# A change to a kernel

A Trainium2 kernel in raw Bass. Each change is traced through the code before it is run; then its result is given, and at the end why.

## The inputs

From the reference program:

~~~python
kernel_name = 'mk_adj_resnorm_d2_adj_r2_a782b7'
_drawn_inputs = setup_inputs
def setup_inputs(seed: int=0):
    np.random.seed(seed)
    _w = jnp.asarray
    def _rec_inputs():
        import jax
        import jax.numpy as jnp
        _gk = jax.random.key(seed)
        x = -0.0002928 + 1 * jax.random.normal(jax.random.fold_in(_gk, 1), (2048, 512), jnp.float32)
        _a = jax.random.bernoulli(jax.random.fold_in(_gk, 2), 0.00390625, (2048, 2048))
        _af = _a.astype(jnp.float32)
        adj = _af
        return (x, adj)
    x, adj = _rec_inputs()
    def _L0_gnn_setup():
        import jax, jax.numpy as jnp
        import numpy as np
        N = 2048
        D_IN = 512
        H = 16
        DH = D_IN // H
        ALPHA = 0.2
        MASK_VAL = -65500.0
        key = jax.random.key(seed)
        ks = jax.random.split(key, 7)
        x = jax.random.normal(ks[0], (N, D_IN), dtype=jnp.float32)
        adj = jax.random.randint(ks[1], (N, N), 0, 2).astype(jnp.float32)
        s = 1.0 / np.sqrt(D_IN)
        W_seq = jax.random.normal(ks[2], (D_IN, D_IN), dtype=jnp.float32) * s
        a1 = jax.random.normal(ks[3], (DH,), dtype=jnp.float32) / np.sqrt(DH)
        a2 = jax.random.normal(ks[4], (DH,), dtype=jnp.float32) / np.sqrt(DH)
        W_out = jax.random.normal(ks[5], (D_IN, D_IN), dtype=jnp.float32) * s
        b_out = jax.random.normal(ks[6], (D_IN,), dtype=jnp.float32) * 0.01
        return {'x': x, 'adj': adj, 'W_seq': W_seq, 'a1': a1, 'a2': a2, 'W_out': W_out, 'b_out': b_out}
    _L0_gnn_all = _L0_gnn_setup()
    _L0_gnn_in = {k: v for k, v in _L0_gnn_all.items() if k in ('W_seq', 'a1', 'a2', 'W_out', 'b_out')}
    del _L0_gnn_all
    def _L1_gnn_setup():
        import jax, jax.numpy as jnp
        import numpy as np
        N = 4096
        D = 512
        def adjacent_mat(adj):
            adj = adj + jnp.eye(adj.shape[0], dtype=adj.dtype)
            deg = jnp.sum(adj, axis=1)
            dinv = jnp.where(deg > 0, deg ** (-0.5), 0.0).astype(adj.dtype)
            return dinv[:, None] * adj * dinv[None, :]
        key = jax.random.key(seed)
        k1, k2 = jax.random.split(key)
        x = jax.random.normal(k1, (N, D), dtype=jnp.float32)
        Coefficient2 = 1e-08 * jnp.ones((N, N), dtype=jnp.float32)
        A = jax.random.uniform(k2, (N, N), dtype=jnp.float32)
        return {'x': x, 'Coefficient2': Coefficient2, 'A': A}
    _L1_gnn_all = _L1_gnn_setup()
    _L1_gnn_in = {k: v for k, v in _L1_gnn_all.items() if k in ()}
    del _L1_gnn_all
    return {'x': x, 'adj': adj, 'L0_gnn_W_seq': _L0_gnn_in['W_seq'], 'L0_gnn_a1': _L0_gnn_in['a1'], 'L0_gnn_a2': _L0_gnn_in['a2'], 'L0_gnn_W_out': _L0_gnn_in['W_out'], 'L0_gnn_b_out': _L0_gnn_in['b_out']}
def setup_inputs(seed=0):
    import zlib
    import numpy as np
    out = dict(_drawn_inputs(seed))
    spreads = {}
    factors = {}
    for name, (base, spread) in spreads.items():
        noise = np.random.default_rng([zlib.crc32(name.encode()), seed]).standard_normal(out[name].shape)
        drawn = base * np.exp(spread * noise) if base else spread * noise
        out[name] = jnp.asarray(drawn.astype(out[name].dtype))
    for name, factor in factors.items():
        out[name] = (out[name] * factor).astype(out[name].dtype)
    return out
~~~

## The kernel

This version passes the check below. Parts that the changes do not touch are left out, as marked.

~~~python
import concourse.bass as bass
from concourse import mybir
from contextlib import ExitStack
N, D, H = 2048, 512, 16
P = 128
NB = N // P
KB = D // P
DH = D // H
C = DH + 1
CH = 512
IPB = 4
NG = NB // IPB
VC = 2 * C
GC = 2 * VC
# ... lines 15 to 21 stand in the diff
VSCALE = 64.0
EPS = 1e-5
ALPHA = 0.2
fp32 = mybir.dt.float32
fp16 = mybir.dt.float16
fp8 = mybir.dt.float8e4
fp8w = mybir.dt.float8e5
u8 = mybir.dt.uint8
i8 = mybir.dt.int8
u32 = mybir.dt.uint32
ALU = mybir.AluOpType
ACT = mybir.ActivationFunctionType
AX = mybir.AxisListType
# ... lines 35 to 47 stand in the diff
UNITS = [(4 * R + i, c) for R, c in QUADS for i in range(4)]
NU = len(UNITS)
KEPT = 3 * NB // 4
S_AT = 5
def build(nc, x, x_turned, adj_turned, w_seq, a1, a2, w_out, b_out, out):
    ctx = ExitStack()
    with ctx:
        def sb(name, shape, dt):
            return ctx.enter_context(nc.sbuf_tensor(name, shape, dt))
        def sem(name):
            return ctx.enter_context(nc.semaphore(name))
        K = 1024
        NST = 4
        adjT = sb("adjT", [P, NB, N], u8)
        S8 = sb("S8", [P, NB, N], u8)
        big = sb("big", [P, 64 * K], u8)
        seq = sb("seq", [P, NB, H, C], fp32)
        rows = sb("rows", [P, 2, N], fp32)
        vals = sb("vals", [P, 2, NB, 3 * VC], fp16)
        Rl = sb("Rl", [P, NB, C], fp32)
        Nm = sb("Nm", [P, NB, C], fp32)
        Wt = sb("Wt", [P, NB, 2, C], fp32)
        up = sb("up", [P, NB, H], fp32)
        bcol = sb("bcol", [P, NB, H], fp32)
        negb = sb("negb", [P, NB, H], fp32)
# ... lines 73 to 94 left out
        fill = spare[:, 0:N // 2].bitcast(u8).rearrange("p (c n) -> p c n", c=NG)
        sums16 = spare[:, N // 2:N // 2 + CH]
        wab = spare[:, N:N + 256].bitcast(fp32).rearrange("p (k n) -> p k n", k=KB)
        a12 = spare[:, N + 256:N + 384].bitcast(fp32).rearrange("p (s n) -> p s n", s=2)
        xT = seq[:, :, :, :].rearrange("p b h c -> p b (h c)")[:, :, 0:D].rearrange("p b (k i) -> p b k i", k=KB)
        W = rows[:, 1, :].rearrange("p (k n) -> p k n", k=KB)
        wtmp = big[:, 32 * K:48 * K].bitcast(fp32).rearrange("p (s k n) -> p s k n", s=2, k=KB)
        abrow = big[:, 48 * K:50 * K].bitcast(fp32)
# ... lines 103 to 105 left out
        WO = big[:, 32 * K:40 * K].bitcast(fp32).rearrange("p (k n) -> p k n", k=KB)
        bias = big[:, 40 * K:42 * K].bitcast(fp32)
        rf = rows[:, :, :].rearrange("p s n -> p (s n)")
# ... lines 109 to 112 left out
        hT = vf[:, 0:1024].rearrange("p (s k n) -> p s k n", s=2, k=KB)
# ... lines 114 to 117 left out
        psum = ctx.enter_context(nc.psum_tensor("pb", [P, 8, CH], fp32))
        pb = [psum[:, k, :] for k in range(8)]
        def sums(k, part):
            return psum[:, NG * k:NG * (k + 1), :].rearrange("p b (i w) -> p (b i) w", i=IPB)[:, :, part * C:(part + 1) * C]
        a_dram = nc.dram_tensor("a_rows", (H, N), fp32, kind="Internal").ap()
        w_in = [sem(f"w_in{k}") for k in range(KB)]
# ... lines 124 to 133 left out
        seq_ok = sem("seq_ok")
        ab_mm = sem("ab_mm")
        ab_ok = sem("ab_ok")
        near_ok = sem("near_ok")
        sums_mm = sem("sums_mm")
        sums_ok = sem("sums_ok")
        fill_mm = sem("fill_mm")
        fill_ok = sem("fill_ok")
        near_full = sem("near_full")
        kept_ok = sem("kept_ok")
        s_turned = sem("s_turned")
        s_ok = sem("s_ok")
        abrow_mm = sem("abrow_mm")
        abrow_ok = sem("abrow_ok")
        arow_out = sem("arow_out")
        prep = sem("prep")
        bmax_p = sem("bmax_p")
        top_turned = sem("top_turned")
        top_ok = sem("top_ok")
        top_mm = sem("top_mm")
        bmax_ok = sem("bmax_ok")
        e_in = sem("e_in")
        e_ok = sem("e_ok")
        scal_ok = sem("scal_ok")
        rows_in = [sem(f"rows_in{k}") for k in range(2)]
        act_masked = sem("act_masked")
        dve_cmp = sem("dve_cmp")
        masked = sem("masked")
        built = sem("built")
        weighted_ok = sem("weighted_ok")
        high_ok = sem("high_ok")
        rest_ok = sem("rest_ok")
        vals_ok = sem("vals_ok")
        group_done = sem("group_done")
        low_ok = sem("low_ok")
        low_read = sem("low_read")
        scaled_ok = sem("scaled_ok")
        banks_read = sem("banks_read")
        recip_ok = sem("recip_ok")
        hid_ok = sem("hid_ok")
        last_sums = sem("last_sums")
        last_recip = sem("last_recip")
        last_ok = sem("last_ok")
        deg_mm = sem("deg_mm")
        deg_sum = sem("deg_sum")
        deg_r = sem("deg_r")
        deg_ok = sem("deg_ok")
        wo_in = sem("wo_in")
        h_turned = sem("h_turned")
        hT_ok = sem("hT_ok")
        o_mm = sem("o_mm")
        xres_in = [sem(f"xres_in{k}") for k in range(2)]
        t_ok = sem("t_ok")
        ex_ok = sem("ex_ok")
        less1 = sem("less1")
        elu_ok = sem("elu_ok")
# ... lines 190 to 206 left out
        block = ctx.enter_context(nc.Block())
        near_v = adj_turned.rearrange("(b p) n -> b p n", p=P)
        x_v = x.rearrange("(b p) n -> b p n", p=P)
        out_v = out.rearrange("(b p) n -> b p n", p=P)
        def times_a(engine, s, done):
            engine.tensor_tensor(wtmp[:, s, :, :].rearrange("p k (h d) -> p (k h) d", d=DH),
                                 W.rearrange("p k (h d) -> p (k h) d", d=DH),
                                 a12[:, s, :].unsqueeze(1).broadcast_to((P, KB * H, DH)),
                                 ALU.mult).then_inc(done, 1)
        def bank_of(n):
            return (2 * n + 4) % 8
        @block.sync
        def _(sp):
            def load_x(q):
                b0, b1 = XCUTS[q], XCUTS[q + 1]
                sp.dma_start(xT[:, b0:b1, :, :].rearrange("p b k i -> p b (k i)"), x_turned[:, b0:b1, :])\
                  .then_inc(x_in[q], 16)
            load_x(0)
            for k in range(KB):
                sp.dma_start(W[:, k, :], w_seq[k * P:(k + 1) * P, :]).then_inc(w_in[k], 16)
            sp.dma_start(a12[:, 0, :], a1.rearrange("(o d) -> o d", o=1).broadcast_to((P, DH))).then_inc(a12_in, 16)
            sp.dma_start(a12[:, 1, :], a2.rearrange("(o d) -> o d", o=1).broadcast_to((P, DH))).then_inc(a12_in, 16)
            for q in range(1, len(XCUTS) - 1):
                load_x(q)
            for b in range(NB):
# ... lines 232 to 246 stand in the diff
                sp.dma_start(rows[:, 1, at], a_dram[1:2, at].broadcast_to((P, N // RQ))).then_inc(rows_in[1], 16)
            with sp.Fori(0, (H - 2) // 2) as hp:
                for k in range(2):
                    h = hp * 2 + k
                    sp.wait_ge(masked, hp * (2 * NB) + NB * (k + 1))
                    for q in range(RQ):
                        at = slice(q * (N // RQ), (q + 1) * (N // RQ))
                        if q:
                            sp.wait_ge(rows_in[k], hp * (16 * RQ) + 16 * (RQ + q))
                        sp.dma_start(rows[:, k, at], a_dram[bass.ds(h + 2, 1), at].broadcast_to((P, N // RQ)))\
                          .then_inc(rows_in[k], 16)
            sp.wait_ge(group_done, NG * H)
            sp.dma_start(WO, w_out.rearrange("(k p) n -> p k n", p=P)).then_inc(wo_in, 16)
            sp.dma_start(bias, b_out.rearrange("(o d) -> o d", o=1).broadcast_to((P, D))).then_inc(bias_in, 16)
            sp.wait_ge(group_done, NG * (H + 1))
            for b in range(NB):
                if b >= 2:
                    sp.wait_ge(elu_ok, b - 1)
                sp.dma_start(xres[:, b % 2, :], x_v[b]).then_inc(xres_in[b % 2], 16)
            for b in range(NB):
                sp.wait_ge(o_ok, b + 1)
                sp.dma_start(out_v[b], o_sb[:, b % 2, :]).then_inc(out_done[b % 2], 16)
            for k in range(2):
                sp.wait_ge(out_done[k], 16 * NB // 2)
        @block.gpsimd
        def _(pool):
            pool.memset(ident[:, :], 0.0).then_inc(consts, 1)
            pool.memset(chalf[:, :], -0.5).then_inc(consts, 1)
            pool.memset(ones16[:, :], 1.0).then_inc(consts, 1)
            pool.memset(ones8[:, :], 56.0).then_inc(consts, 1)
            pool.wait_ge(consts, 1)
            pool.affine_select(out=ident[:, :], in_=ident[:, :], compare_op=ALU.not_equal, fill=1.0,
                               base=0, pattern=[[-1, P]], channel_multiplier=1).then_inc(consts, 1)
            for k in range(KB):
                pool.wait_ge(w_in[k], 16)
            pool.wait_ge(a12_in, 32)
            times_a(pool, 0, wmul1)
            def first_values(before, j0, j1):
                n, nb = before, j1 - j0
                w, t, dst = Wt[:, j0:j1, 0, :], Wt[:, j0:j1, 1, :], vals[:, 0, j0:j1, :]
                for kind in (0, 1):
                    c0 = kind * C
                    pool.wait_ge(built, n)
                    pool.tensor_tensor(w, seq[:, j0:j1, 0, :], vv[:, kind, j0:j1, 0:1].broadcast_to((P, nb, C)),
# ... lines 291 to 303 left out
            for q in range(Q):
                j0, j1 = QCUTS[q], QCUTS[q + 1]
# ... lines 306 to 310 left out
            pool.sem_inc(vals_ok, 1)
# ... lines 312 to 326 left out
                pool.tensor_scalar(rstd[:, s:s + 1], mv[:, s, 1:2], 1.0, EPS, ALU.mult, ALU.add).then_inc(var_ok, 1)
                pool.wait_ge(var_ok, n + 1)
                pool.tensor_tensor(rstd[:, s:s + 1], rstd[:, s:s + 1], chalf[:, 0:1], ALU.pow).then_inc(rstd_ok, 1)
        @block.scalar
        def _(act):
            def near(b):
                act.wait_ge(adj_in[b % NST], 16 * (b // NST + 1))
                act.activation(adjT[:, b, :].bitcast(fp8), stage[:, b % NST, :], ACT.Copy, scale=ADJ1,
                               accum_out=rsum[:, b:b + 1], saturate=False).then_inc(near_ok, 1)
            def seq_out(b):
                act.wait_ge(seq_mm, b + 1)
                act.activation(seq[:, b, :, 0:DH], pb[SEQ_BANK[b]][:, :].rearrange("p (h d) -> p h d", h=H),
                               ACT.Copy).then_inc(seq_ok, 1)
            def compare(slot, t, h):
                act.activation(masks[:, slot, t, :].bitcast(i8), rows[:, 1 - slot, :], ACT.Sign,
                               bias=negb[:, t, bass.ds(h, 1)], scale=-1.0).then_inc(act_masked, 1)
            def late(k, heads):
                act.wait_ge(group_done, (heads + 1) * NG)
                act.wait_ge(low_read, heads)
                act.activation(Rl[:, :, :], sums(k, 2), ACT.Copy, scale=1.0 / VLOW).then_inc(low_ok, 1)
            def last_late(k, g):
                blocks = slice(IPB * g, IPB * (g + 1))
                act.wait_ge(group_done, H * NG + g + 1)
                act.activation(Rl[:, blocks, :], sums(k, 2)[:, blocks, :], ACT.Copy, scale=1.0 / VLOW).then_inc(low_ok, 1)
            for b in range(3):
# ... lines 352 to 359 stand in the diff
            near(5)
            seq_out(7)
            near(6)
            act.wait_ge(e_in, 1)
# ... lines 364 to 391 stand in the diff
                act.wait_ge(rows_in[(k + 1) % 2], next_rows)
                for t in range(NACT):
                    compare(k, t, h + 1)
            act.wait_ge(group_done, NG)
            head(0, 0, 16 * RQ)
            with act.Fori(0, H // 2 - 1) as hp:
                for k, h0 in ((1, 1), (0, 2)):
                    late(1 - k, hp * 2 + h0)
                    head(hp * 2 + h0, k, hp * (16 * RQ) + 16 * RQ * (1 + (h0 + 1) // 2))
            late(0, H - 1)
            act.wait_ge(low_read, H)
            for g in range(NG):
                last_late(1, g)
            def turn(b, count, k0, k1):
                act.wait_ge(h_turned, count)
                if b >= 2:
                    act.wait_ge(o_mm, b - 1)
                act.activation(hT[:, b % 2, k0:k1, :],
                               pb[b % 2][:, k0 * P:k1 * P].rearrange("p (k n) -> p k n", k=k1 - k0),
                               ACT.Copy).then_inc(hT_ok, 1)
            def expo(b):
                act.wait_ge(t_ok, b + 1)
                if b >= 2:
                    act.wait_ge(res_ok, b - 1)
# ... lines 416 to 421 left out
                act.activation(dst, t3[:, n % 2, :], ACT.Copy, scale=LOW).then_inc(part_ok, 1)
            for b in range(2):
                turn(b, b + 1, 0, EARLY)
            for b in range(2):
                turn(b, b + 3, EARLY, KB)
            for b in range(NB + 3):
                if b < NB:
                    expo(b)
                if b + 2 < NB:
                    turn(b + 2, b + 5, 0, KB)
                if 2 <= b < NB + 2:
                    z_high(b - 2)
                if b >= 3:
                    lowpart(b - 3, z16[:, b - 3, 1, :])
            def lowsum(n):
                act.wait_ge(p2_mm_low, n + 1)
                if n >= 2:
                    act.wait_ge(p2_sum, n - 1)
                act.activation(t2[:, n % 2, :], pb[bank_of(n) + 1][:, :], ACT.Copy, scale=1.0 / LOW)\
                   .then_inc(p2_low, 1)
            for b in range(NB):
                lowsum(b)
                lowpart(NB + b, r16[:, b, 1, :])
            for b in range(NB):
# ... lines 446 to 451 stand in the diff
            times_a(dve, 1, wmul)
            for s, product in ((1, wmul), (0, wmul1)):
                dve.wait_ge(product, 1)
                dve.tensor_reduce(wab[:, :, s * H:(s + 1) * H],
                                  wtmp[:, s, :, :].rearrange("p k (h d) -> p k h d", d=DH),
                                  axis=AX.X, op=ALU.add).then_inc(wab_ok, 1)
            dve.wait_ge(consts, 5)
            dve.tensor_copy(ident8[:, :], ident[:, :], saturate=False).then_inc(consts, 1)
            dve.tensor_scalar(ident_s[:, :], ident[:, :], S_SCALE, None, ALU.mult, saturate=False).then_inc(consts, 1)
            dve.tensor_copy(pick[:, :, :], ident[:, 0:P:2 * H].unsqueeze(2).broadcast_to((P, 4, P))).then_inc(consts, 1)
            dve.wait_ge(consts, 8)
            def maximum():
                ab_v = pb[AB_BANK][:, :].rearrange("p (m c s h) -> p c m s h", m=4, c=4, s=2)
                dve.wait_ge(ab_mm, 1)
                dve.tensor_copy(up[:, :, :].rearrange("p (c m) h -> p c m h", c=4), ab_v[:, :, :, 0, :]).then_inc(ab_ok, 1)
                dve.tensor_copy(bcol[:, :, :].rearrange("p (c m) h -> p c m h", c=4), ab_v[:, :, :, 1, :]).then_inc(ab_ok, 1)
                dve.wait_ge(ab_ok, 2)
                dve.tensor_reduce(bmaxp[:, :], bcol[:, :, :].rearrange("p b h -> p h b"), axis=AX.X,
                                  op=ALU.max).then_inc(bmax_p, 1)
                dve.tensor_scalar(negb[:, :, :], bcol[:, :, :], -1.0, None, ALU.mult).then_inc(prep, 1)
            def top_of():
                dve.wait_ge(top_turned, 1)
                dve.tensor_reduce(top[:, 0:1], pb[AB_BANK][0:H, 0:P], axis=AX.X, op=ALU.max).then_inc(top_ok, 1)
                dve.wait_ge(top_ok, 1)
                dve.tensor_scalar(top[:, 1:1 + H], ident[0:H, 0:H], top[:, 0:1], None, ALU.mult).then_inc(top_ok, 1)
            def less_max():
                dve.wait_ge(top_mm, 1)
                dve.tensor_copy(bmax[:, :], pb[AB_BANK][:, P:P + H]).then_inc(bmax_ok, 1)
                dve.wait_ge(bmax_ok, 1)
                bm = bmax[:, :].unsqueeze(1).broadcast_to((P, NB, H))
                dve.wait_ge(prep, 1)
                dve.tensor_tensor(bcol[:, :, :], bcol[:, :, :], bm, ALU.subtract).then_inc(prep, 1)
                dve.tensor_tensor(Wt[:, :, 0, 0:H], up[:, :, :], bm, ALU.add).then_inc(prep, 1)
                dve.wait_ge(prep, 3)
                dve.tensor_scalar(Wt[:, :, 0, 0:H], Wt[:, :, 0, 0:H], 0.0, None, ALU.max).then_inc(e_in, 1)
            def s_out(n):
                r, c = UNITS[n]
                at = slice(c * CH, (c + 1) * CH)
                dve.wait_ge(s_turned, n + 1)
                dve.tensor_tensor(S8[:, r, at].bitcast(fp8), pb[S_BANK + n % 4][:, :], adjT[:, r, at].bitcast(fp8),
                                  ALU.add, saturate=False).then_inc(s_ok, 1)
            def own_compare(slot, t, h):
                dve.tensor_scalar(masks[:, slot, t, :], rows[:, 1 - slot, :], negb[:, t, bass.ds(h, 1)],
                                  ONE8, ALU.is_gt, ALU.mult).then_inc(dve_cmp, 1)
            def cut(slot, t):
                m = masks[:, slot, t, :].bitcast(u32)
                dve.tensor_tensor(m, m, adjT[:, t, :].bitcast(u32), ALU.bitwise_and).then_inc(masked, 1)
            def s_outs(n0, n1):
                for n in range(n0, n1):
                    s_out(n)
            def whole_rows(t0, t1):
                for t in range(t0, t1):
                    own_compare(1, NACT0 + t, 0)
            def empties(c):
                dve.wait_ge(fill_mm, c + 1)
                dve.tensor_scalar(fill[:, c, :], pb[S_BANK + c][:, :], 0.0, ONE8, ALU.is_equal, ALU.mult)\
                   .then_inc(fill_ok, 1)
            def filled(c):
                at = slice(c * CH, (c + 1) * CH)
                a = adjT[:, :, at].bitcast(u32)
                dve.wait_ge(fill_ok, c + 1)
                dve.tensor_tensor(a, a, fill[:, c, :].bitcast(u32).unsqueeze(1).broadcast_to((P, NB, CH // 4)),
                                  ALU.bitwise_or).then_inc(near_full, 1)
            def first_cut(c):
                at = slice(c * CH, (c + 1) * CH)
                m = masks[:, 1, :, at].bitcast(u32)
                dve.wait_ge(near_full, c + 1)
# ... lines 519 to 552 stand in the diff
            row_sums = pb[AB_BANK][:, 0:NB].rearrange("p (m c) -> p c m", m=4)
            dve.tensor_tensor(deg[:, :].rearrange("p (c m) -> p c m", c=4), row_sums,
                              rsum[:, :].rearrange("p (c m) -> p c m", c=4), ALU.add).then_inc(deg_sum, 1)
            dve.tensor_scalar(full[:, :].rearrange("p (c m) -> p c m", c=4), row_sums, 0.0, 1.0 / ADJ1,
# ... lines 557 to 565 stand in the diff
                dve.wait_ge(s_turned, n + 2)
                dve.tensor_tensor(S8[:, r, row].bitcast(fp8), pb[NG * k + 2][:, :], S8[:, r, row].bitcast(fp8),
                                  ALU.add, saturate=False).then_inc(s_ok, 1)
                dve.tensor_tensor(S8[:, KEPT:, col].bitcast(fp8), pb[NG * k + 3][:, :].rearrange("p (j n) -> p j n", j=4),
                                  S8[:, KEPT:, col].bitcast(fp8), ALU.add, saturate=False).then_inc(s_ok, 1)
            def s_corner(k):
                dve.wait_ge(s_turned, 4 * NB)
                for i in range(4):
                    at = S8[:, KEPT + i, 3 * CH:].bitcast(fp8)
                    dve.tensor_tensor(at, pb[NG * k + i][:, :], at, ALU.add, saturate=False).then_inc(s_ok, 1)
            def slot_step(slot, s, h, acts, cmps, nact=NACT):
                own = s < NB - nact
                if own:
                    own_compare(slot, nact + s, h)
                dve.wait_ge(act_masked, acts + (s + 1))
                cut(slot, s)
                if own:
                    dve.wait_ge(dve_cmp, cmps + (s + 1))
                    cut(slot, nact + s)
            def weighted(h):
                dve.tensor_tensor(Wt[:, :, :, :], seq[:, :, bass.ds(h, 1), :].broadcast_to((P, NB, 2, C)),
                                  vv[:, :, :, bass.ds(h, 1)].rearrange("p k b o -> p b k o").broadcast_to((P, NB, 2, C)),
                                  ALU.mult).then_inc(weighted_ok, 1)
            def high(slot, heads):
                dve.wait_ge(weighted_ok, heads)
# ... lines 591 to 602 left out
            def joined(k, heads):
                dve.wait_ge(group_done, (heads + 1) * NG)
                dve.wait_ge(low_ok, heads)
                dve.wait_ge(hid_ok, heads)
                dve.tensor_tensor(Nm[:, :, :], sums(k, 1), Rl[:, :, :], ALU.add).then_inc(low_read, 1)
            def scaled(h, heads):
                dve.wait_ge(low_read, heads + 1)
                dve.tensor_tensor(Nm[:, :, :], Nm[:, :, :], up[:, :, bass.ds(h, 1)].broadcast_to((P, NB, C)),
                                  ALU.mult).then_inc(scaled_ok, 1)
            def whole(k, heads):
                dve.wait_ge(scaled_ok, heads)
                dve.tensor_tensor(Nm[:, :, :], sums(k, 0), Nm[:, :, :], ALU.add).then_inc(banks_read, 1)
            def inverse(heads):
                dve.wait_ge(banks_read, heads + 2)
                dve.reciprocal(recip[:, :], Nm[:, :, DH]).then_inc(recip_ok, 1)
            def divided(h, heads):
                dve.wait_ge(recip_ok, heads)
                dve.tensor_tensor(hid[:, :, bass.ds(h * DH, DH)], Nm[:, :, 0:DH],
                                  recip[:, :].unsqueeze(2).broadcast_to((P, NB, DH)), ALU.mult).then_inc(hid_ok, 1)
# ... lines 622 to 637 left out
            def head(h):
                k = h % 2
                dve.wait_ge(rows_in[(k + 1) % 2], 16 * RQ * (1 + (h + 1) // 2))
                for s in range(NACT):
                    slot_step(k, s, h + 1, NACT0 + NACT * h, NDVE0 + NDVE * h)
                    if s == S_AT and 1 <= h <= KEPT:
                        s_pair(h - 1, 1 - k)
                    if s == S_AT and h == KEPT + 1:
                        s_corner(1 - k)
            dve.wait_ge(vals_ok, 1)
            dve.wait_ge(near_ok, NB)
# ... lines 649 to 653 left out
            def last_group(g, h, k):
                blocks = slice(IPB * g, IPB * (g + 1))
                done = NG * h + g + 1
                dve.wait_ge(low_ok, H + g)
                dve.wait_ge(group_done, NG + done)
# ... lines 659 to 661 left out
                dve.tensor_tensor(Nm[:, blocks, :], Nm[:, blocks, :], up[:, blocks, h:h + 1].broadcast_to((P, IPB, C)),
# ... lines 663 to 671 left out
            dve.wait_ge(hid_ok, H)
            for g in range(NG):
                last_group(g, H - 1, 1)
            dve.wait_ge(last_ok, NG)
            dve.reciprocal(recip[:, :], Nm[:, :, DH]).then_inc(last_recip, 1)
            dve.wait_ge(last_recip, 1)
            dve.tensor_tensor(hid[:, :, (H - 1) * DH:H * DH], Nm[:, :, 0:DH],
                              recip[:, :].unsqueeze(2).broadcast_to((P, NB, DH)), ALU.mult).then_inc(hid_ok, 1)
# ... lines 680 to 756 left out
        def _(pe):
            i8m = ident8[:, :]
            pe.sem_inc(group_done, NG)
            def project(b, k0, k1):
                bank = pb[SEQ_BANK[b]]
                if k0 == 0 and b in XCUTS and b < FIRST:
                    pe.wait_ge(x_in[XCUTS.index(b)], 16)
                if k0 == 0 and b >= FIRST:
                    pe.wait_ge(seq_ok, b - FIRST + 1 if b < FIRST + 2 else b - 1)
                for k in range(k0, k1):
                    if b == 0:
                        pe.wait_ge(w_in[k], 16)
                    last = pe.matmul(bank[:, :], xT[:, b, k, :], W[:, k, :], start=(k == 0), stop=(k == KB - 1))
                if k1 == KB:
                    last.then_inc(seq_mm, 1)
            def add_rows(b0, b1):
                pe.wait_ge(near_ok, b1)
                for b in range(b0, b1):
                    for c in range(4):
                        last = pe.matmul(pb[SUM_BANK][2 * H * c:2 * H * (c + 1), :], ones8[:, :].bitcast(fp8),
                                         adjT[:, b, c * CH:(c + 1) * CH].bitcast(fp8), start=(b == 0), stop=(b == NB - 1))
                        if b == NB - 1:
                            last.then_inc(sums_mm, 1)
# ... lines 780 to 788 left out
            def turns(n0, n1):
                if n0 == 0:
                    pe.wait_ge(seq_ok, FIRST)
                for n in range(n0, n1):
                    if n >= 4:
                        pe.wait_ge(s_ok, n - 3)
                    turn(pb[S_BANK + n % 4], adjT, *UNITS[n])
            for b in range(FIRST):
                project(b, 0, KB)
            pe.wait_ge(wab_ok, 2)
            for q, b in enumerate(XCUTS[:-1]):
                if b >= FIRST:
                    pe.wait_ge(x_in[q], 16)
            for k in range(KB):
                for c in range(4):
                    last = pe.matmul(pb[AB_BANK][2 * H * c:2 * H * (c + 1), :], wab[:, k, :], xT[:, 4 * c:4 * c + 4, k, :],
                                     start=(k == 0), stop=(k == KB - 1))
                    if k == KB - 1:
                        last.then_inc(abrow_mm, 1)
            project(6, 0, 2)
            pe.wait_ge(consts, 8)
            pe.wait_ge(abrow_ok, 1)
            for m in range(4):
                last = pe.matmul(pb[AB_BANK][:, m * P:(m + 1) * P], abrow[:, m * P:(m + 1) * P], ident[:, :],
                                 start=True, stop=True)
            last.then_inc(ab_mm, 1)
            project(6, 2, KB)
            pe.wait_ge(ab_ok, 2)
            pe.wait_ge(bmax_p, 1)
            pe.transpose(pb[AB_BANK][0:H, 0:P], bmaxp[:, :], ident[:, :]).then_inc(top_turned, 1)
            project(7, 0, 2)
            pe.wait_ge(top_ok, 2)
            pe.matmul(pb[AB_BANK][:, P:P + H], ones16[:, :], top[:, 1:1 + H], start=True, stop=True).then_inc(top_mm, 1)
            project(7, 2, KB)
            add_rows(0, 4)
# ... lines 824 to 845 stand in the diff
                pe.matmul(pb[S_BANK + c][:, :], pick[:, c, :], sums16, start=True, stop=True).then_inc(fill_mm, 1)
            pe.wait_ge(bmax_ok, 1)
            for m in range(4):
                last = pe.matmul(pb[AB_BANK][:, 4 * m:4 * m + 4], sums16[:, m * P:(m + 1) * P], pick[:, :, 0],
                                 start=(m == 0), stop=(m == 3), skip_group_check=True)
            last.then_inc(deg_mm, 1)
            pe.wait_ge(seq_ok, NB)
            def gate(bank, clear):
                pe.matmul(bank[:, CH - 1:CH], adjT[:, 0, 0:2 * P].bitcast(fp16), adjT[:, 0, 0:2].bitcast(fp16),
# ... lines 855 to 861 stand in the diff
                                     S8[:, r, (KEPT + j) * P:(KEPT + j + 1) * P].bitcast(fp8), i8m,
                                     start=(j == 0), stop=(j == 3), skip_group_check=True)
                last.then_inc(s_turned, 1)
            def s_corner(k):
                pe.wait_ge(banks_read, KEPT + 3)
                for i in range(4):
                    turn(pb[NG * k + i], S8, KEPT + i, 3)
            def head(h):
                k = h % 2
                slot = 1 - k
                pe.wait_ge(vals_ok, h + 1)
                pe.wait_ge(banks_read, h + 1)
                if h == 1:
                    pe.wait_ge(deg_r, 1)
                if h == KEPT + 2:
                    pe.wait_ge(s_ok, 4 * NB)
                for g in range(NG):
                    bank = pb[NG * k + g]
                    if h == 0:
                        pe.wait_ge(near_full, g + 1)
                    if g == 2 and 2 <= h <= KEPT + 1:
                        pe.wait_ge(s_ok, NU + 2 * (h - 1))
                    gate(bank, True)
                    for i in range(IPB):
                        ib = IPB * g + i
                        for jb in range(NB):
                            pe.matmul(bank[:, i * IW + C:i * IW + C + VC],
                                      adjT[:, jb, ib * P:(ib + 1) * P].bitcast(fp8),
                                      vals[:, k, jb, GC:GC + VC], start=False, stop=False, skip_group_check=True)
                if h > 0:
                    pe.wait_ge(masked, NB * (h + 1))
                    gate(pb[NG * k], False)
                for g in range(NG):
                    bank = pb[NG * k + g]
                    if h == 0:
                        pe.wait_ge(masked, g + 1)
                        gate(bank, False)
                    for i in range(IPB):
                        ib = IPB * g + i
                        for jb in range(NB):
                            mask = masks[:, slot, jb, ib * P:(ib + 1) * P]
                            pe.matmul(bank[:, i * IW:i * IW + VC], mask.bitcast(fp8), vals[:, k, jb, 0:VC],
                                      start=False, stop=False, skip_group_check=True)
                            last = pe.matmul(bank[:, i * IW:i * IW + VC], mask.bitcast(fp8w), vals[:, k, jb, VC:GC],
                                             start=False, stop=(jb == NB - 1), skip_group_check=True)
                    last.then_inc(group_done, 1)
                    if g == 0 and 1 <= h <= KEPT:
                        s_pair(h - 1, 1 - k)
                    if g == 0 and h == KEPT + 1:
                        s_corner(1 - k)
            for h in range(H):
                head(h)
            def turn_h(b, k0, k1):
                for k in range(k0, k1):
                    last = pe.transpose(pb[b % 2][:, k * P:(k + 1) * P], hid[:, b, k * P:(k + 1) * P], ident[:, :])
                last.then_inc(h_turned, 1)
            def project_out(b, k0, k1):
                for k in range(k0, k1):
                    last = pe.matmul(pb[2 + b % 2][:, :], hT[:, b % 2, k, :], WO[:, k, :],
                                     start=(k == 0), stop=(k == KB - 1))
                if k1 == KB:
                    last.then_inc(o_mm, 1)
            pe.wait_ge(banks_read, 2 + (H - 1))
            pe.wait_ge(hid_ok, 1 + EARLY * P // DH)
# ... lines 926 to 931 left out
            pe.wait_ge(hid_ok, 1 + H)
            for b in range(2):
                turn_h(b, EARLY, KB)
            for b in range(NB):
                if 2 <= b + 1 < NB:
                    pe.wait_ge(hT_ok, b + 2)
                    turn_h(b + 1, 0, KB)
# ... lines 939 to 941 left out
                project_out(b, EARLY if b < 2 else 0, KB)
# ... lines 943 to 962 left out
            two_products(0, S8, z16, 0)
            pe.wait_ge(t_ok, NB)
            for n in range(2, NB):
                product(n, S8, z16)
            two_products(NB, adjT, r16, NB)
            for n in range(NB + 2, 2 * NB):
                product(n, adjT, r16)
_INS = ["x", "L0_gnn_W_seq", "L0_gnn_a1", "L0_gnn_a2", "L0_gnn_W_out", "L0_gnn_b_out"]
def kernel(**inputs):
# ... lines 972 to 981 left out
    out = nc.dram_tensor("out_0", (N, D), fp32, kind="ExternalOutput").ap()
    turned = _np.ascontiguousarray(arrays["in_x"].reshape(NB, P, KB, P).transpose(3, 0, 2, 1)).reshape(P, NB, D)
    arrays["in_x_turned"] = turned
    args.insert(1, nc.dram_tensor("in_x_turned", turned.shape, fp32, kind="ExternalInput").ap())
    near = _np.ascontiguousarray(_np.asarray(inputs["adj"]).T)
    arrays["in_adj_turned"] = near
    args.insert(2, nc.dram_tensor("in_adj_turned", near.shape, fp32, kind="ExternalInput").ap())
# ... lines 989 to 991 left out
~~~

## The check

Each version is built for the chip and then run in the instruction-level simulator with its race detector on. The run must end, and the outputs must be finite and agree with the reference within bounds. A version can fail by a data race, a semaphore race, a deadlock, NaN or inf, wrong values, a read of memory that it has not written, or a refusal by the build. The simulator fills memory that was never written with NaN and refuses most reads of bytes that still belong to an earlier tile. The race detector takes semaphore waits and drains, with what follows from them, as order. Queue order serves between TensorE's matmuls and transposes, except in the row-tile case below; on another engine it does not order a compute instruction's write after an earlier compute instruction's read, whatever the distance. It also counts as data races, when nothing orders them, two engines on one PSUM bank and 32-partition quadrant, reads included; two matmuls from different row tiles of one tiling mode into one bank and quadrant; and two Pool instructions in which different Q7 cores both read or both write the same 16 partitions, the cores being counted from each operand's start partition. A wait on an engine's compute instruction covers its earlier compute instructions. Most reads of SBUF or PSUM bytes last written under another tensor's name are refused, padding included.

## Change 1, to the kernel above

~~~diff
--- before.py
+++ after.py
@@ -15,7 +15,7 @@
 IW = CH // IPB
 NACT = 11
 NDVE = NB - NACT
-NACT0 = 6
+NACT0 = 9
 NDVE0 = NB - NACT0
 LOW = 2.0 ** 11
 VLOW = 2.0 ** 7
@@ -35,13 +35,12 @@
 ONE8 = 8.0
 ADJ1 = 2.0 ** -6
 S_SCALE = 2.0 ** -5
-QCUTS = [0, 4, 8, 12, 14, NB]
+QCUTS = [0, 4, 8, 12, 15, NB]
 Q = len(QCUTS) - 1
 EARLY = KB - 1
 FIRST = 6
 SEQ_BANK = [0, 1, 3, 4, 5, 6] + [b % 2 for b in range(FIRST, NB)]
 SUM_BANK, S_BANK, AB_BANK = 2, 3, 7
-ROWS_OUT = 7
 RQ = 4
 XCUTS = [0, 1, 2, 4, 8, 12, NB]
 QUADS = [(0, 0), (1, 1), (0, 1), (1, 0), (2, 2), (0, 2), (2, 0), (1, 2), (2, 1)]
@@ -232,15 +231,9 @@
                 if b >= NST:
                     sp.wait_ge(near_ok, b - NST + 1)
                 sp.dma_start(stage[:, b % NST, :], near_v[b]).then_inc(adj_in[b % NST], 16)
-                if b == ROWS_OUT:
-                    sp.wait_ge(abrow_ok, 1)
-                    for c in range(4):
-                        sp.dma_start(a_dram[:, c * CH:(c + 1) * CH], abrow[2 * H * c:2 * H * c + H, :])\
-                          .then_inc(arow_out, 16)
-                    sp.wait_ge(arow_out, 64)
-                    for q in range(RQ):
-                        at = slice(q * (N // RQ), (q + 1) * (N // RQ))
-                        sp.dma_start(rows[:, 0, at], a_dram[0:1, at].broadcast_to((P, N // RQ))).then_inc(rows_in[0], 16)
+            sp.dma_start(S8[:, 0:KEPT, 3 * CH:], adjT[:, 0:KEPT, 3 * CH:]).then_inc(kept_ok, 16)
+            sp.wait_ge(near_ok, NB)
+            sp.dma_start(S8[:, KEPT:, :], adjT[:, KEPT:, :]).then_inc(kept_ok, 16)
             sp.wait_ge(seq_mm, NB)
             for q in range(RQ):
                 at = slice(q * (N // RQ), (q + 1) * (N // RQ))
@@ -352,8 +345,13 @@
                 near(b)
             act.wait_ge(abrow_mm, 4)
             act.activation(abrow, pb[AB_BANK][:, :], ACT.Copy).then_inc(abrow_ok, 1)
+            act.wait_ge(abrow_ok, 1)
+            for c in range(4):
+                act.dma_start(a_dram[:, c * CH:(c + 1) * CH], abrow[2 * H * c:2 * H * c + H, :]).then_inc(arow_out, 16)
             for b in range(FIRST):
                 seq_out(b)
+            act.wait_ge(arow_out, 64)
+            act.dma_start(rows[:, 0, :], a_dram[0:1, :].broadcast_to((P, N))).then_inc(rows_in[0], 16 * RQ)
             near(3)
             near(4)
             seq_out(6)
@@ -364,28 +362,32 @@
             act.activation(vv[:, 0, :, :], bcol[:, :, :], ACT.Exp).then_inc(e_ok, 1)
             act.activation(vv[:, 1, :, :], bcol[:, :, :], ACT.Exp, scale=ALPHA).then_inc(e_ok, 1)
             act.activation(up[:, :, :], Wt[:, :, 0, 0:H], ACT.Exp, scale=ALPHA - 1.0).then_inc(e_ok, 1)
+            near(7)
             seq_out(8)
-            near(7)
             near(8)
+            act.wait_ge(rows_in[0], 16 * RQ)
+            compare(1, 0, 0)
             seq_out(9)
             near(9)
+            near(10)
             seq_out(10)
-            near(10)
+            compare(1, 1, 0)
+            near(11)
             seq_out(11)
-            near(11)
             near(12)
+            compare(1, 2, 0)
+            near(13)
             seq_out(12)
-            near(13)
+            near(14)
             seq_out(13)
-            near(14)
             near(15)
             seq_out(14)
-            act.wait_ge(rows_in[0], 16 * RQ)
-            compare(1, 0, 0)
+            compare(1, 3, 0)
+            compare(1, 4, 0)
             seq_out(15)
             act.wait_ge(sums_mm, 4)
             act.activation(sums16, pb[SUM_BANK][:, :], ACT.Copy).then_inc(sums_ok, 1)
-            for t in range(1, NACT0):
+            for t in range(5, NACT0):
                 compare(1, t, 0)
             act.wait_ge(near_ok, NB)
             def head(h, k, next_rows):
@@ -446,6 +448,9 @@
                 lowsum(NB + b)
         @block.vector
         def _(dve):
+            dve.sem_inc(low_read, 1)
+            dve.sem_inc(banks_read, 2)
+            dve.sem_inc(hid_ok, 1)
             for k in range(KB):
                 dve.wait_ge(w_in[k], 16)
             dve.wait_ge(a12_in, 32)
@@ -519,34 +524,28 @@
                 dve.tensor_tensor(m, m, adjT[:, :, at].bitcast(u32), ALU.bitwise_and).then_inc(masked, 1)
             maximum()
             top_of()
+            less_max()
             s_outs(0, 4)
-            less_max()
             dve.wait_ge(e_ok, 3)
             for kind, sign in ((0, 1.0), (1, -1.0)):
                 dve.tensor_scalar(vv[:, kind, :, :], vv[:, kind, :, :], sign * VSCALE * VLOW, None,
                                   ALU.mult).then_inc(scal_ok, 1)
             dve.wait_ge(rows_in[0], 16 * RQ)
-            whole_rows(0, 4)
-            s_outs(4, 8)
-            whole_rows(4, 6)
-            s_outs(8, 16)
-            whole_rows(6, NDVE0)
-            s_outs(16, 24)
-            dve.wait_ge(near_ok, KEPT)
-            late = adjT[:, 0:KEPT, 3 * CH:].bitcast(u32)
-            dve.tensor_tensor(S8[:, 0:KEPT, 3 * CH:].bitcast(u32), late, late, ALU.bitwise_and).then_inc(kept_ok, 1)
-            s_outs(24, NU)
-            dve.wait_ge(near_ok, NB)
-            late = adjT[:, KEPT:, :].bitcast(u32)
-            dve.tensor_tensor(S8[:, KEPT:, :].bitcast(u32), late, late, ALU.bitwise_and).then_inc(kept_ok, 1)
+            whole_rows(0, 3)
+            s_outs(4, 16)
+            whole_rows(3, 5)
+            s_outs(16, NU)
+            whole_rows(5, NDVE0)
             dve.wait_ge(s_ok, NU)
-            dve.wait_ge(kept_ok, 2)
+            dve.wait_ge(kept_ok, 32)
             for c in range(NG):
                 empties(c)
                 filled(c)
-            dve.wait_ge(act_masked, NACT0)
-            dve.wait_ge(dve_cmp, NDVE0)
-            for c in range(NG):
+                if c == 2:
+                    dve.wait_ge(act_masked, NACT0)
+                    dve.wait_ge(dve_cmp, NDVE0)
+                    first_cut(0)
+            for c in range(1, NG):
                 first_cut(c)
             dve.sem_inc(masked, NB - NG)
             dve.wait_ge(deg_mm, 1)
@@ -557,9 +556,6 @@
                               ALU.is_gt, ALU.mult).then_inc(prep, 1)
             dve.wait_ge(deg_sum, 1)
             dve.tensor_scalar(deg[:, :], deg[:, :], 0.5 / ADJ1, 1.0, ALU.mult, ALU.add).then_inc(deg_r, 1)
-            dve.sem_inc(low_read, 1)
-            dve.sem_inc(banks_read, 2)
-            dve.sem_inc(hid_ok, 1)
             def s_pair(r, k):
                 n = NU + 2 * r
                 row, col = slice(3 * CH, N), slice(r * P, (r + 1) * P)
@@ -824,22 +820,24 @@
             turns(0, 4)
             project(8, 0, KB)
             project(9, 0, KB)
-            add_rows(4, 7)
+            add_rows(4, 8)
+            turns(4, 8)
             project(10, 0, KB)
-            add_rows(7, 8)
-            turns(4, 8)
+            turns(8, 16)
             project(11, 0, KB)
-            turns(8, 16)
             project(12, 0, KB)
-            add_rows(8, 11)
-            project(13, 0, KB)
-            add_rows(11, 12)
-            turns(16, 24)
-            project(14, 0, KB)
-            turns(24, NU)
-            add_rows(12, 13)
+            add_rows(8, 12)
+            turns(16, 20)
+            project(13, 0, 2)
+            turns(20, 24)
+            project(13, 2, KB)
+            turns(24, 28)
+            project(14, 0, 2)
+            turns(28, 32)
+            project(14, 2, KB)
+            turns(32, NU)
             project(15, 0, KB)
-            add_rows(13, NB)
+            add_rows(12, NB)
             pe.wait_ge(sums_ok, 1)
             pe.wait_ge(s_ok, NU)
             for c in range(4):
@@ -855,7 +853,7 @@
                           start=clear, stop=True, skip_group_check=True)
             def s_pair(r, k):
                 pe.wait_ge(banks_read, r + 3)
-                pe.wait_ge(kept_ok, 2)
+                pe.wait_ge(kept_ok, 32)
                 turn(pb[NG * k + 2], S8, r, 3)
                 for j in range(4):
                     last = pe.matmul(pb[NG * k + 3][:, j * P:(j + 1) * P],
~~~

### Trace

1. Diff inventory, in order.
- NACT0 goes 6→9, so NDVE0 goes 10→7 (slot 1 masks of head 0).
- QCUTS fourth cut 14→15; Q stays 5. ROWS_OUT goes.
- SP: the `a_dram`/`rows[:,0]` traffic leaves; two DMAs adjT→S8 on `kept_ok` arrive.
- ACT: issues the four `a_dram` stores and one row load that adds 64 to `rows_in[0]`; near/seq_out/compare are reordered.
- DVE: `low_read`, `banks_read`, `hid_ok` get their starting counts at the top; `less_max` precedes `s_outs(0,4)`; comparisons are regrouped; the S8 copies go; `first_cut(0)` moves inside the fill loop.
- PE: add_rows, turns and project are reordered; `kept_ok` threshold 2→32.

2. Counts. ACT compares t=0, 1, 2, 3, 4 and then range(5,9): nine, matching `act_masked` ≥ 9. DVE runs whole_rows(0,3), (3,5), (5,7): seven, on blocks 9..15. Later heads take NACT0 and NDVE0 as base. The counts agree. The QCUTS pieces are 4, 4, 4, 3, 1 blocks and cover 16; the Pool waits per piece are left out.

3. Does ACT overwrite live bytes with t=6..8? The definition of `masks` is left out; its use, [slot, 16, 2048] bytes, fills `big` if it lies there, so slot 1 would start at 32K. t=8 would then be 48K–50K, which is `abrow`, and t=0..7 would be `wtmp`. Readers of `abrow` are the stores, covered by ACT's `wait_ge(arow_out, 64)`, and the PE matmuls, covered by ab_mm → DVE → `e_in`, which ACT waits for. The `wtmp` reductions precede `e_in` on DVE and deliver `wab_ok`, on which PE's abrow_mm depends. Those two reuses are ordered.

4. ACT's DMAs. `act.wait_ge(abrow_ok, 1)` puts the copy before the stores, and arow_out 64 is four full counts before the load of row 0. An increment of 64 is allowed by the Trainium skill's DMA page: the sequencer adds the excess over 16, and only the full value means landed. Readers wait for `16 * RQ` = 64, the full value. SP's later thresholds start at 80 and follow its own loads.

5. SP's read of `a_dram[1:2]` lost its own wait on arow_out. It now follows near_ok ≥ 16; near(3) and later are issued by ACT after arow_out 64, so the order carries over. Writing `rows[:,1]` over W still follows seq_mm 16.

6. S8 copies. The first DMA follows trip b=15, whose wait is near_ok ≥ 12; KEPT is 12, so adjT[0:12] is written. The second follows near_ok ≥ 16. s_out writes S8 rows 0..11, columns 0..1535; the DMAs write columns 1536 onward and rows 12..15, disjoint. `filled` alters adjT only after DVE's `kept_ok` ≥ 32, both full counts. The removed DVE wait on near_ok NB is replaced through SP's wait before the second DMA, which also covers `rsum`. PE's s_pair waits for 32 too.

7. Turn order. `turn`'s body is left out; S needs blocks 4c..4c+3 and r. turns(4,8) follow add_rows(4,8) and near_ok 8; turns(8,16) use quads (0,1), (1,0), within 0..7; turns(16,36) follow add_rows(8,12). All blocks exist by then.

8. Deadlock trial. ACT reaches `e_in` after seq_out(7); less_max needs only top_mm, not s_turned. seq_out(8) needs project(8), which needs seq_ok 7: present. add_rows(4,8) needs near(7), placed before seq_out(8). project(10) needs seq_ok 9 and turns(4,8) need s_ok 1..4, from s_outs(0,4). turns(8,16) need s_ok up to 12 from s_outs(4,16), preceded by `e_ok` 3, the two `vv` scalings, row 0 and three compares. seq_out(11) needs project(11), seq_ok 10. turns(20,24) need s_ok up to 20, after whole_rows(3,5). project(13,2,KB) feeds seq_out(13); project(14) needs seq_ok 13; project(15) needs 14; add_rows(12,16) need near(15), earlier than seq_out(14). sums_mm then releases the last four compares. DVE's wait for nine masks sits after empties(2), whose fill_mm comes from PE after sums_ok and s_ok 36. No cycle.

9. Split project(13) and (14): bank 1 or 0 stays open while turns write banks 3..6. A start flag clears only its own bank, so the sums survive.

10. Early `banks_read` +2. head(0) used to wait until DVE's preamble ended. Banks 0 and 1 are covered by seq_ok 16, bank 2 by sums_ok, bank 3 (read by empties(0)) by near_full 4 at g=3. adjT chunk g is covered by near_full g+1; the gate reads columns 0..255, chunk 0. head(1) uses banks 4..7: empties are done by near_full 4, and bank 7's degree reads precede the instruction that gives `deg_r`. head(2) needs 3, a real `whole`. The early `low_read` and `hid_ok` serve only head 0's results.

11. What of `masked` at h=0? PE waits g+1 while DVE does first_cut(1..3), then `dve.sem_inc(masked, NB - NG)` with no wait. Formerly `banks_read` followed a wait on deg_sum and so covered every cut; now this is the only guard. The Trainium skill's PSUM page says a sequencer-only increment can fire while earlier engine work is in flight. If sem_inc is such an instruction, masked may reach 13 and pass g=1 before first_cut(1) ends. first_cut(0) is safe, because near_full 4 before first_cut(3) comes from filled(3), which is later in DVE order. The check says that a wait on an engine's compute instruction covers its earlier compute instructions; under that, the +12 comes after the four cuts' increments, and thresholds 2..4 are met by their own cuts. The printed rule leans towards closure, but this stays an exposure.

12. first_cut(0) before filled(3): it reads and writes chunk 0 only, with near_full ≥ 1 and both mask counts held. filled(3) touches chunk 3 of adjT. PE's `masked` ≥ 1 then opens chunk 0 alone.

13. Weighing. Counts, deadlock and the moved copies are held by printed lines; the aliases rest on `masks` filling `big`. The riskiest new access is PE's read of head 0's mask chunks 1..3, ordered by `pe.wait_ge(masked, g + 1)` if DVE's sem_inc follows its earlier cuts, as the stated rule suggests. Failing that, a semaphore race would be met first. The forecast is a pass, with that reservation.

Verdict before the run: it passes the check (chance of passing: 66 in 100).

### Result

The version failed with a semaphore race.

~~~text
SemaphoreRace: PE (I-3627) waits for semaphore $150 masked >= 2, which can be met by DVE (I-1255) (incremented it to 2) and also by DVE (I-1260) (incremented it to 16): on hardware the wait may pass after either.
~~~

## Trying a fix

Step 11 found this. `masked >= 2` is met by DVE's I-1255, likely `first_cut(1)`, or by I-1260, whose 16 is 4 + 12: `dve.sem_inc(masked, NB - NG)`. That increment needs a DVE wait for all four cuts, because the early `banks_read` no longer holds PE back.

~~~diff
--- before.py
+++ after.py
@@ -548,4 +548,5 @@
             for c in range(1, NG):
                 first_cut(c)
+            dve.wait_ge(masked, NG)
             dve.sem_inc(masked, NB - NG)
             dve.wait_ge(deg_mm, 1)
~~~

The four `first_cut` calls supply exactly NG counts, so the new wait ends and puts the +12 after each increment that PE's thresholds 1 to 4 count; an increment so ordered is safe. The total stays 16 and DVE waits only for its own earlier work, so no cycle arises. The remaining risk is a fault hidden behind this one, in the early `banks_read` or in the reused bytes of masks whose layout is left out. Chance of passing: 86 in 100.

The patched version passed the check.

The run confirms that `dve.wait_ge(masked, NG)` before the bulk increment is enough for the check; the patched version was not run on a chip. It cures the fault and keeps all of the change. It adds one order: DVE passes to the degree work only after the four cuts have finished. Another place to mend is the `banks_read` start count, put back after the wait on `deg_sum`; that gives up the earlier start of head 0 and was not run.

## Why change 1 failed

For a wait for at least a count, an increment that the wait did not count, that no earlier wait of the waiting engine covers, and that is large enough to meet it in place of a counted one, is safe only when it is ordered after the wait, or after the increments that the wait counted. For thresholds 2 to 4 the bulk increment had neither order. Threshold 1 alone was safe: `first_cut(3)` waits for `near_full` 4, raised by `filled(3)` after `first_cut(0)`. Before the change, the late start count of `banks_read` protected the other thresholds.

The rule on the chip's side is in the Trainium skill's PSUM page: semaphore operations run on the sequencer, which waits only for dispatch. A chip could let PE read mask chunks 1 to 3 before their bitwise AND finishes. That harm depends on timing and was not run.

The trace in hindsight. Step 11 reached the right lines and even the value 13, then leaned towards closing them: "the +12 comes after the four cuts' increments". It misapplied "a wait on an engine's compute instruction covers its earlier compute instructions". That rule orders what follows a wait on an engine instruction. It does not hold a sequencer's increment behind cuts still in flight.

The doubt "If sem_inc is such an instruction" was answerable, since the page that the step names lists semaphore operations as sequencer-only. Step 11 had also named what the old `banks_read` order had covered, so the loss was in hand. Step 10 treated the moved increment as a question of banks and `adjT` chunks.

Step 13 then leaned on the same reading and forecast a pass. Its reservation, that a semaphore race would be met first, was right. The patched version left the counts of step 4 and the S8 copies of step 6 as they were, and it passed.

To carry over. When a bare `sem_inc` on a start gate is moved earlier, list every increment the old position ordered before the waiter. If another bare `sem_inc` shares a semaphore with increments from engine instructions, check whether it can meet a lower threshold while those instructions are in flight.
